# A change to a kernel

A Trainium2 kernel in Tile. Each change is traced through the code before it is run; then its result is given, and at the end why.

## The inputs

The reference program's inputs, by name, type and shape:

~~~text
x: float32 [4, 512, 128, 64]
L0_conv_ln_attn_g: float32 [8192]
L0_conv_ln_attn_b: float32 [8192]
L0_conv_ln_freq_g: float32 [8192]
L0_conv_ln_freq_b: float32 [8192]
L0_conv_ln_time_g: float32 [8192]
L0_conv_ln_time_b: float32 [8192]
L0_conv_Wk: float32 [8192, 64]
L0_conv_Wv: float32 [8192, 64]
L0_conv_Wr: float32 [8192, 64]
L0_conv_Wo: float32 [64, 8192]
L0_conv_w_decay: float32 [64]
L0_conv_freq_W: float32 [64, 64, 3]
L0_conv_freq_b: float32 [64]
L0_conv_time_W: float32 [8192, 1, 3]
L0_conv_time_b: float32 [8192]
L0_conv_time_ln_g: float32 [8192]
L0_conv_time_ln_b: float32 [8192]
L0_conv_ffn_W1: float32 [64, 256]
L0_conv_ffn_b1: float32 [256]
L0_conv_ffn_W2: float32 [256, 64]
L0_conv_ffn_b2: float32 [64]
L1_conv_w_real: float32 [64, 128, 128]
L1_conv_w_imag: float32 [64, 128, 128]
~~~

## The kernel

This version passes the check below. Parts that the changes do not touch are left out, as marked.

~~~python
from contextlib import ExitStack
import numpy as np
import concourse.bass as bass
import concourse.tile as tile
from concourse import mybir
from concourse.masks import make_identity
from concourse._compat import with_exitstack
F32 = mybir.dt.float32
AF = mybir.ActivationFunctionType
ALU = mybir.AluOpType
PSUM = bass.MemoryType.PSUM
DRAM = bass.MemoryType.DRAM
P = 128
T = 512
NF = 128
H = 64
D = NF * H
NCH = D // P
SL = 512
NS = D // SL
NPR = NCH // 2
NT = T // P
S = 64
FF = 4 * H
M = 128
KMA = 25
HALO = KMA // 2
TURN = 16
MODES = np.concatenate([np.arange(0, M, 4), np.arange(2, M, 4), np.arange(1, M, 2)])
IMAG = np.roll(MODES, H)
HALVES = np.arange(D).reshape(-1, 2, 2, 2, H)
HALVES[:, 1] = HALVES[:, 1, :, ::-1].copy()
HALVES = HALVES.reshape(D)
EPS = 1e-5
# ... lines 35 to 60 left out
):
    B = x.shape[0]
    dram = ctx.enter_context(tc.tile_pool(name="dram", bufs=1, space=DRAM))
    x4 = [dram.tile([T, D], F32, tag=f"x4_{b}", name=f"x4_{b}") for b in range(B)]
# ... lines 65 to 67 left out
def layer0(ctx, tc, dram, x, xt, vecs, wkvr, wo, wdec, wconv, fbias, w1, fb1, w2, fb2, x4):
    nc = tc.nc
    B = x.shape[0]
    x2d = [dram.tile([NCH, P, T], F32, tag=f"x2_{b}", name=f"x2_{b}") for b in range(B)]
    tod = [dram.tile([NCH, P, T], F32, tag=f"to_{b}", name=f"to_{b}") for b in range(B)]
    cgd = dram.tile([NCH, 2, P], F32, tag="cgd", name="cgd")
    decay = ctx.enter_context(tc.tile_pool(name="decay", bufs=1))
    fr = ctx.enter_context(tc.tile_pool(name="fr", bufs=3))
    const = ctx.enter_context(tc.tile_pool(name="const", bufs=1))
    bk = ctx.enter_context(tc.tile_pool(name="bk", bufs=2))
    rowp = ctx.enter_context(tc.tile_pool(name="rowp", bufs=1))
    tiny = ctx.enter_context(tc.tile_pool(name="tiny", bufs=2))
    ps_a = ctx.enter_context(tc.tile_pool(name="ps_a", bufs=1, space=PSUM))
    ps_c = ctx.enter_context(tc.tile_pool(name="ps_c", bufs=1, space=PSUM))
    ps_s = ctx.enter_context(tc.tile_pool(name="ps_s", bufs=1, space=PSUM))
    ps_m = ctx.enter_context(tc.tile_pool(name="ps_m", bufs=1, space=PSUM))
    ps_p = ctx.enter_context(tc.tile_pool(name="ps_p", bufs=1, space=PSUM))
    def two(pool, tag):
        return pool.tile([P, 2, SL], F32, tag=tag, name=tag)
    ident = const.tile([P, P], F32, name="ident")
    make_identity(nc, ident)
    mhalf = const.tile([P, NT], F32, name="mhalf")
    nc.gpsimd.memset(mhalf, -0.5)
    ones = const.tile([P, 32], F32, name="ones")
    nc.gpsimd.memset(ones, 1.0)
    pick = const.tile([P, 2], F32, name="pick")
    nc.gpsimd.memset(pick, 0.0)
    for q in range(4):
        nc.gpsimd.memset(pick[32 * q : 32 * q + 1, q % 2 : q % 2 + 1], 1.0 / D)
    onesd = const.tile([P, 1], F32, name="onesd")
    nc.gpsimd.memset(onesd, 1.0 / D)
    def load(name, src):
        t = const.tile(list(src.shape), F32, name=name)
        nc.scalar.dma_start(t, src)
        return t
    vec = load("vec", vecs)
    wc_sb = load("wc_sb", wconv)
    dec = load("dec", wdec)
    fb_sb = load("fb_sb", fbias)
    w1_sb = load("w1_sb", w1)
    fb1_sb = load("fb1_sb", fb1)
    w2_sb = load("w2_sb", w2)
    fb2_sb = load("fb2_sb", fb2)
    sel = const.tile([P, 2, 2, S], F32, name="sel")
    for k in range(2):
        for i in range(2):
            nc.vector.tensor_copy(sel[:, k, i, :], ident[:, k * S : (k + 1) * S])
    nc.scalar.activation(dec, dec, AF.Exp)
    nc.scalar.activation(dec, dec, AF.Exp, scale=-1.0)
    decb = decay.tile([P, T], F32, name="decb")
    nc.vector.tensor_copy(decb, dec.to_broadcast([P, T]))
    cgr = const.tile([P, NPR, H], F32, name="cgr")
    at_one = const.tile([P, 2], F32, name="at_one")
    nc.vector.tensor_reduce(at_one[:, 0:1], ident.rearrange("p (q k) -> p q k", k=32)[:, :, 1], mybir.AxisListType.X, ALU.add)
    nc.vector.tensor_scalar(at_one[:, 1:2], at_one[:, 0:1], -1.0, 1.0, ALU.mult, ALU.add)
    tb_all = vec[:, TB, :]
    fix = vec[:, G3 : B3 + 1, :].rearrange("p k c -> p c k")
    AHEAD = 14
    halves = [slice(0, H), slice(H, P)]
    def neighbours(q, c):
        return (c - 1, q), (c + 1, 1 - q)
    def rows_of(q, d):
        return 1 - q if d < 0 else q
    def prepare():
        both = rowp.tile([P, SL], F32, tag="rg", name="both")[:, 0:P].rearrange("p (k c) -> p k c", k=2)
        pcs = two(ps_c, "c"), two(ps_m, "m")
        for k, v in ((0, G2), (1, B2)):
            for r in range(2):
                for q in range(2):
                    j = r if q == 0 else 1 - r
                    o, src = pcs[r][:, k, 0:NCH], vec[:, v, :]
                    at = slice(2 * q + j, NCH, 4)
                    nc.tensor.matmul(
                        o[:, at], lhsT=wc_sb[:, q, 0:P], rhs=src[:, at], start=q == 0, stop=True,
                        skip_group_check=True,
                    )
                for q in range(2):
                    j = r if q == 0 else 1 - r
                    for d, n in neighbours(q, 0):
                        first, last = 2 * q + j, 2 * q + j + NCH - 4
                        first, last = first + 4 * (first + d < 0), last - 4 * (last + d >= NCH)
                        qn = (first + d) // 2 % 2
                        rs = halves[rows_of(qn, d)]
                        nc.tensor.matmul(
                            pcs[r][halves[n], k, first : last + 1 : 4], lhsT=wc_sb[rs, qn, P:],
                            rhs=vec[rs, v, first + d : last + d + 1 : 4], start=False, stop=True,
                            skip_group_check=True,
                        )
        for r in range(2):
            for q in range(2):
                at = slice(2 * q + (r if q == 0 else 1 - r), NCH, 4)
                nc.vector.tensor_scalar_mul(both[:, 0, at], pcs[r][:, 0, at], -1.0)
                nc.vector.tensor_scalar(both[:, 1, at], pcs[r][:, 1, at], fb_sb, None, ALU.add)
        pg = two(ps_c, "c")
        nc.tensor.transpose(pg[:, 0, 0:P], both.rearrange("p k c -> p (k c)"), ident)
        cgt = rowp.tile([P, SL], F32, tag="state", name="cgt")[:, 0:P]
        nc.vector.tensor_copy(cgt, pg[:, 0, 0:P])
        for k in range(2):
            nc.scalar.dma_start(cgd[:, k, :], cgt[k * NCH : (k + 1) * NCH, :])
        cg4 = cgd.rearrange("(i j) k (h m) -> h j k i m", j=2, h=2)
        for h in range(2):
            for j in range(2):
                q = 32 * (2 * h + j)
                nc.scalar.dma_start(cgr[q : q + 2, :, :], cg4[h, j])
        t012 = rowp.tile([P, SL], F32, tag="rg", name="t012")[:, 0 : 3 * NCH].rearrange("p (k c) -> p k c", k=3)
        t0, t1, t2 = t012[:, 0, :], t012[:, 1, :], t012[:, 2, :]
        nc.vector.tensor_tensor(t0, vec[:, W0, :], vec[:, B3, :], ALU.mult)
        nc.vector.tensor_tensor(t1, vec[:, W1, :], vec[:, B3, :], ALU.mult)
        nc.vector.tensor_tensor(t1, t1, t0, ALU.add)
        nc.vector.tensor_tensor(t2, vec[:, W2, :], vec[:, B3, :], ALU.mult)
        nc.vector.tensor_tensor(t2, t2, t1, ALU.add)
        nc.vector.tensor_tensor(tb_all, vec[:, TB, :], t2, ALU.add)
        for k in (W0, W1, W2):
            nc.vector.tensor_tensor(vec[:, k, :], vec[:, k, :], vec[:, G3, :], ALU.mult)
        nc.vector.tensor_scalar_mul(fix[:, :, 0], t1, -1.0)
        nc.vector.tensor_scalar_mul(fix[:, :, 1], t0, -1.0)
    sums = {}
    def rsqrt(rs, var):
        nc.gpsimd.tensor_scalar(rs, var, EPS, None, ALU.add)
        nc.gpsimd.tensor_tensor(rs, rs, mhalf, ALU.pow)
    def cols(name):
        return tiny.tile([P, NT], F32, tag=name, name=name)
    def spread(ps, col):
        for t in range(NT):
            nc.tensor.matmul(
                ps[:, t * P : (t + 1) * P], lhsT=col[:, t : t + 1].to_broadcast([P, P]), rhs=ident,
                start=True, stop=True,
            )
    def add_up(st, i, pair, squares, first, last):
        for j in range(2):
            for k, src in ((0, pair), (1, squares)):
                q = 2 * j + k
                nc.tensor.matmul(
                    st[32 * q : 32 * q + 32, :], lhsT=ones, rhs=src[:, j, :],
                    start=first, stop=last,
                )
    def finish(st, bank, tag):
        s_sb = rowp.tile([P, SL], F32, tag="s", name="s_sb")
        nc.scalar.copy(s_sb, st)
        yield CHAIN
        pm = bank()
        for t in range(NT):
# ... lines 210 to 213 left out
        me = tiny.tile([P, NT, 2], F32, tag=f"me{tag}", name="me")
        nc.vector.tensor_copy(me.rearrange("p t k -> p (t k)"), pm[:, 0 : 2 * NT])
        return me[:, :, 0], me[:, :, 1]
    def moments(mean, square, tag):
        var, rs, mrs = cols(f"var{tag}"), cols(f"rs{tag}"), cols(f"mrs{tag}")
        nc.vector.tensor_tensor(var, mean, mean, ALU.mult)
        nc.vector.tensor_tensor(var, square, var, ALU.subtract)
        rsqrt(rs, var)
        nc.vector.tensor_tensor(mrs, mean, rs, ALU.mult)
        return rs, mrs
    def rows(bank, a, b, names):
        both = rowp.tile([P, 2, SL], F32, tag=names, name=names)
        for k, col in enumerate((a, b)):
            pb = bank()
            spread(pb, col)
            nc.scalar.copy(both[:, k, :], pb)
            yield CHAIN
        return both[:, 0, :], both[:, 1, :]
    def pair_of(row):
        return row.unsqueeze(1).to_broadcast([P, 2, SL])
    def load_x(b, i):
        xp = fr.tile([P, 2, SL], F32, tag="xp", name="xp")
        nc.sync.dma_start(xp, xt[b, 2 * i : 2 * i + 2].rearrange("c p t -> p c t"))
        return xp
    def spare(tag, n):
        return fr.tile([P, 2, n], F32, tag=tag, name=tag, bufs={"z": 4, "wx": 2}.get(tag, 3))
    def c_bank():
        return two(ps_c, "c")
    def of_a():
        return two(ps_a, "a")[:, 0, :]
    def of_p():
        return ps_p.tile([P, SL], F32, tag="p", name="p")
# ... lines 246 to 253 left out
    free_s = [True]
    feeding = [False]
    held = [False]
    narrowly = set()
    unscanned = [True]
    def project(b):
        pa = two(ps_m, "m") if b == 1 else two(ps_a, "a")
        held[0] = b == 1
        if b == 0:
            psum_w = ps_p.tile([P, SL], F32, tag="p", name="psum_w")
        stt = rowp.tile([P, NT, NS, 6], F32, tag="stt", name="stt")
        def token_major(i, xk):
            s, h = i // 2, i % 2 * 2
            nc.sync.dma_start(
                xk, x[b, h * P : (h + 2) * P, s * SL : (s + 1) * SL].rearrange("(t p) d -> p t d", p=P)
            )
            return xk
        def statistics(i, xk):
            s, h = i // 2, i % 2 * 2
            for t in range(2):
                stats = nc.vector.bn_stats(stt[:, h + t, s, :], xk[:, t, :])
                if b > 1:
                    tc.keep_in_program_order(stats)
        def weights(i):
            if i < NPR:
                w = spare("wx", 4 * S + SL).rearrange("p k n -> p (k n)")[:, 0 : 16 * S]
                w = w.rearrange("p (c s) -> p c s", c=4)
                nc.sync.dma_start(w, wkvr[2 * i : 2 * i + 4, :, 0 : 4 * S].rearrange("c p s -> p c s"))
                for k in range(2):
                    ws[i + k] = w[:, 2 * k : 2 * k + 2, :]
        def scale_weights(i, wq, pinned=False):
            for j in range(2):
                w = wq[:, j, 0 : 3 * S]
                scaled = nc.vector.tensor_scalar_mul(w, w, vec[:, G1, 2 * i + j : 2 * i + j + 1])
                if pinned:
                    tc.keep_in_program_order(scaled)
        ws, xps, xks = {}, {}, {}
        if b > 1:
            weights(0)
            scale_weights(0, ws[0])
            xps[0] = load_x(b, 0)
        for i in range(NPR):
            first, last = i == 0, i == NPR - 1
            if b > 1:
                xks[i] = token_major(i, two(bk, "sq" if i % 2 else "x2"))
                if i % 2 == 0:
                    weights(i + 2)
                if not last:
                    xps[i + 1] = load_x(b, i + 1)
                wq, xp = ws.pop(i), xps.pop(i)
                for k in (i - 2, NPR - 2, NPR - 1) if last else (i - 2,):
                    if k in xks:
                        statistics(k, xks.pop(k))
            else:
                if unscanned[0]:
                    wq, xk = two(fr, "x1")[:, :, 0 : 4 * S + 3], spare("z", SL)
                else:
                    both = spare("wx", 4 * S + SL)
                    wq, xk = both[:, :, 0 : 4 * S], both[:, :, 4 * S :]
                n = 4 * S + 2 * (b == 0)
                nc.sync.dma_start(wq[:, :, 0 : n], wkvr[2 * i : 2 * i + 2, :, 0 : n].rearrange("c p s -> p c s"))
                xp = load_x(b, i)
                statistics(i, token_major(i, xk))
            if b == 0:
                nc.gpsimd.memset(wq[:, :, n:], 1.0)
                for j in range(2):
                    c = 2 * i + j
# ... lines 321 to 327 left out
            elif not last:
                scale_weights(i + 1, ws[i + 1], True)
            for j in range(2):
                for k in range(2):
                    nc.tensor.matmul(
                        pa[:, k, :], lhsT=wq[:, j, k * P : (k + 1) * P], rhs=xp[:, j, :],
                        start=first and j == 0, stop=last and j == 1,
                    )
                yield 1.0
        kvrg = rowp.tile([P, 2, SL], F32, tag="kvrg", name="kvrg")
        nc.scalar.copy(kvrg, pa)
        held[0] = False
        projected[b] = (kvrg, stt, psum_w) if b == 0 else (kvrg, stt)
    def scan(b):
        kvrg, stt, *left = projected.pop(b)
        bank = of_p if b == 1 else of_a
        rs, sq = cols("rs1"), cols("sq1")
        mean = cols("mean1")
        var = cols("var1")
        mv = tiny.tile([P, NT, 2], F32, tag="mv", name="mv")
# ... lines 348 to 352 left out
        nc.vector.tensor_copy(var, mv[:, :, 1])
        rsqrt(rs, var)
        if b == 0:
            psum_w, = left
            w_sb = rowp.tile([P, SL], F32, tag="rg", name="w_sb")
            nc.vector.tensor_copy(w_sb[0 : S + 2, 0 : 4 * S + 3], psum_w[0 : S + 2, 0 : 4 * S + 3])
            twice = rowp.tile([P, SL], F32, tag="state", name="twice")
# ... lines 360 to 373 left out
            gw = sums["gw"] = const.tile([P, 3], F32, name="gw")
            bw = sums["bw"] = const.tile([P, 3], F32, name="bw")
# ... lines 376 to 378 left out
            qo = sums["qo"] = const.tile([P, S + 1], F32, name="qo")
            nc.vector.tensor_copy(qo[S:P, 0:S], pq[S:P, 0:S])
            nc.vector.tensor_scalar_mul(qo[S:P, S:], pq[S:P, S + 2 :], 1.0 / D)
        gw, bw, qo = sums["gw"], sums["bw"], sums["qo"]
        rb, mb = yield from rows(bank, rs, mean, "rm" if b > 1 else "rm3")
        if b == 0:
            kv = two(fr, "x1")
        else:
            kv = spare("wx", 4 * S + SL)[:, :, 0:SL]
        for k in range(2):
# ... lines 389 to 392 left out
            )
            nc.vector.scalar_tensor_tensor(kv[:, k, :], mb, gw[:, k : k + 1], pk, ALU.mult, ALU.add)
            nc.vector.tensor_tensor(kv[:, k, :], kv[:, k, :], rb, ALU.mult)
            yield CHAIN
        pr = bank()
        nc.tensor.matmul(
# ... lines 399 to 401 left out
        rg = rowp.tile([P, SL], F32, tag="rg", name="rg")
        nc.vector.scalar_tensor_tensor(rg, mb, gw[:, 2:3], pr, ALU.mult, ALU.add)
        nc.vector.tensor_tensor(rg, rg, rb, ALU.mult)
        nc.scalar.activation(rg, rg, AF.Sigmoid, bias=bw[:, 2:3])
        nc.vector.tensor_scalar(kv[:, 1, :], kv[:, 1, :], bw[:, 1:2], None, ALU.add)
        nc.vector.scalar_tensor_tensor(kv[:, 0, :], kv[:, 0, :], bw[:, 0:1], kv[:, 1, :], ALU.add, ALU.mult)
        state = rowp.tile([P, SL], F32, tag="state", name="state")
        nc.vector.tensor_tensor_scan(state, decb, kv[:, 0, :], 0.0, ALU.mult, ALU.add)
        rst = rowp.tile([P, SL], F32, tag="rst", name="rst", bufs=2)
        nc.vector.tensor_tensor(rst, rg, state, ALU.mult)
        yield CHAIN
        pq = bank()
        nc.tensor.matmul(pq[S:P, :], lhsT=qo[S:P, 0:S], rhs=rst[S:P, :], start=True, stop=True)
        hs = rowp.tile([P, SL], F32, tag="rg", name="hs")
        nc.vector.scalar_tensor_tensor(hs[S:P, :], kvrg[S:P, 1, :], 2.0, pq[S:P, :], ALU.mult, ALU.add)
        nc.vector.tensor_tensor(hs[S:P, :], hs[S:P, :], rst[S:P, :], ALU.mult)
        yield CHAIN
        pe = bank()
        for t in range(NT):
            tt = slice(t * P, (t + 1) * P)
            nc.tensor.matmul(pe[:, t : t + 1], lhsT=rst[S:P, tt], rhs=qo[S:P, S:], start=True, stop=True)
            nc.tensor.matmul(pe[:, NT + t : NT + t + 1], lhsT=hs[S:P, tt], rhs=onesd[S:P, :], start=True, stop=True)
        mean2 = cols("mean2")
        nc.vector.tensor_tensor(mean2, pe[:, 0:NT], mean, ALU.add)
        nc.vector.tensor_tensor(sq, pe[:, NT : 2 * NT], sq, ALU.add)
        rs, mrs = moments(mean2, sq, 2)
        scanned[b] = rst, rs, mrs
        unscanned[0] = False
        yield CHAIN
    def attend_and_convolve(b):
        rst, rs, mrs = scanned.pop(b)
        rb, mb = yield from rows(of_a, rs, mrs, "rm4" if b == 1 else "rm")
        nc.vector.tensor_scalar(mb, mb, at_one[:, 1:2], at_one[:, 0:1], ALU.mult, ALU.add)
        x1s, zs, ws, waiting = {}, {}, {}, {}
        def attend(i):
            xp = load_x(b, i)
            wo_sb = fr.tile([P, P], F32, tag="wo", name="wo_sb")
            nc.sync.dma_start(wo_sb, wo[:, i, :])
            at = two(ps_a, "a")
            for j in range(2):
                js = slice(j * S, (j + 1) * S)
                nc.tensor.matmul(at[:, j, :], lhsT=wo_sb[js, :], rhs=rst[js, :], start=True, stop=True)
            x1 = x1s[i] = fr.tile([P, 2, SL], F32, tag="x1", name="x1")
            nc.vector.tensor_tensor(x1, at, xp, ALU.add)
            z = fr.tile([P, 2, SL], F32, tag="z", name="z", bufs=4)
            for j in range(2):
                zs[2 * i + j] = z[:, j, :]
            nc.vector.tensor_tensor(z, x1, pair_of(rb), ALU.mult)
        def scaled(i):
            wcs = fr.tile([P, 2, P + H], F32, tag="wcs", name="wcs")
            for j in range(2):
                c = 2 * i + j
                ws[c] = wcs[:, j, :]
                nc.scalar.mul(wcs[:, j, :], wc_sb[:, i % 2, :], vec[:, G2, c : c + 1])
        def convolve(i):
            cv = c_bank() if i % 2 or held[0] else two(ps_m, "m")
            for h in range(2):
                for j in range(2):
                    q = 32 * (2 * h + j)
                    nc.tensor.matmul(
                        cv[h * H : (h + 1) * H, j, :], lhsT=cgr[q : q + 2, i, :], rhs=mb[q : q + 2, :],
                        start=True, stop=False,
                    )
            for j in range(2):
                c = 2 * i + j
                for n, h in neighbours(i % 2, c):
                    if 0 <= n < NCH:
                        rs = halves[rows_of(n // 2 % 2, n - c)]
                        nc.tensor.matmul(
                            cv[halves[h], j, :], lhsT=ws[n][rs, P:], rhs=zs[n][rs, :], start=False, stop=False
                        )
            for j in range(2):
                c = 2 * i + j
                nc.tensor.matmul(cv[:, j, :], lhsT=ws[c][:, 0:P], rhs=zs[c], start=False, stop=True)
            nc.scalar.activation(cv, cv, AF.Gelu_apprx_tanh)
            x2 = two(bk, "x2")
            nc.vector.tensor_tensor(x2, cv, x1s.pop(i), ALU.add)
            nc.gpsimd.dma_start(x2d[b][2 * i : 2 * i + 2].rearrange("c p t -> p c t"), x2)
            sq2 = bk.tile([P, 2, SL], F32, tag="sq", name="sq2")
            nc.scalar.activation(sq2, x2, AF.Square)
            for c in (2 * i - 2, 2 * i - 1):
                zs.pop(c, None)
                ws.pop(c, None)
            if i + 2 < NPR:
                scaled(i + 2)
            waiting[i] = x2, sq2
        for i in range(NPR + 3):
            while begin[attend_and_convolve] < b + (min(i, 3) - 3) / 4:
                yield BLOCKED
            if i < 2:
                scaled(i)
            if i < NPR:
                attend(i)
                yield 1.0
            if 1 < i < NPR + 2:
                convolve(i - 2)
                yield 5.0
            while i == 3 and feeding[0]:
                yield BLOCKED
            if i == 3:
                st = ps_s.tile([P, SL], F32, tag="s", name="st")
                free_s[0] = False
            if i > 2:
                add_up(st, i - 3, *waiting.pop(i - 3), i == 3, i == NPR + 2)
                yield 1.0
            if b == 0 and i >= NPR and i < NPR + 2:
                begin[attend_and_convolve] = b + (0.25 if i == NPR else 0.75)
        begin[attend_and_convolve], free_s[0] = b + 1, True
        mean3, sq3 = yield from finish(st, of_a, 3)
        carried[b] = moments(mean3, sq3, 3)
    def fetch(tag, src, b, i):
        t = bk.tile([P, 2, SL], F32, tag=tag, name=tag, bufs=3 if tag == "kx" else 2)
        nc.sync.dma_start(t, src[b][2 * i : 2 * i + 2].rearrange("c p t -> p c t"))
        return t
    def normed(b, i, x2, xr, rb, mb, pinned=False):
        nc.sync.dma_start(x2, x2d[b][2 * i : 2 * i + 2].rearrange("c p t -> p c t"))
        first = nc.vector.tensor_tensor(xr, x2, pair_of(rb), ALU.mult)
        if pinned:
            tc.keep_in_program_order(first)
        nc.vector.tensor_tensor(xr, xr, pair_of(mb), ALU.subtract)
    def tapped(b, i, xr, to, pinned=False):
        for j in range(2):
            c = slice(2 * i + j, 2 * i + j + 1)
            nc.scalar.activation(
                to[:, j, :], xr[:, j, :], AF.Identity, bias=tb_all[:, c], scale=vec[:, W2, c]
            )
            for k, w in ((1, W1), (2, W0)):
                tap = nc.vector.scalar_tensor_tensor(
                    to[:, j, k:], xr[:, j, : SL - k], vec[:, w, c], to[:, j, k:], ALU.mult, ALU.add
                )
                if pinned and j == 0 and k == 1:
                    tc.keep_in_program_order(tap)
        cc = slice(2 * i, 2 * i + 2)
        nc.gpsimd.tensor_tensor(to[:, :, 0:2], to[:, :, 0:2], fix[:, cc, :], ALU.add)
        nc.gpsimd.dma_start(tod[b][cc].rearrange("c p t -> p c t"), to)
    def convolve_ahead(b, bank):
        rb, mb = yield from rows(bank, *carried[b], "rm3")
        ahead[b] = rb, mb
        for i in range(AHEAD):
            xr = spare("x1", SL)
            normed(b, i, xr, xr, rb, mb, True)
            yield
            tapped(b, i, xr, spare("z", SL), True)
            yield
    def convolve_time(b):
        bank = of_a if b == B - 1 else of_p
        made = AHEAD if b in ahead else 0
        moment = carried.pop(b)
        if made:
            rb, mb = ahead.pop(b)
        else:
            rb, mb = yield from rows(bank, *moment, "rm" if b == B - 1 else "rm3")
        st = bank()
        waiting, added = [], 0
        n = NPR - made
        for k in range(n + 2):
            while waiting and waiting[0][0] == k - 2:
                add_up(st, 0, *waiting.pop(0)[1:], added == 0, added == NPR - 1)
                added += 1
            if k < n:
                if b == B - 1:
                    x2, xr, to, sq = spare("xp", SL), spare("x1", SL), spare("z", SL), two(bk, "sq")
                else:
                    x2 = bk.tile([P, 2, SL], F32, tag="kx", name="x2", bufs=3)
                    xr, to = two(bk, "kd"), bk.tile([P, 2, SL], F32, tag="k3", name="to", bufs=3)
                    sq = bk.tile([P, 2, SL], F32, tag="sq4", name="sq4", bufs=2)
                normed(b, made + k, x2, xr, rb, mb, made > 0 and k < 4)
                tapped(b, made + k, xr, to)
                nc.scalar.activation(sq, to, AF.Square)
                waiting.append((k, to, sq))
                i = k * made // n
                if i != (k + 1) * made // n:
                    to = fetch("kh", tod, b, i)
                    sq = bk.tile([P, 2, SL], F32, tag="mid", name="sq5", bufs=4)
                    nc.scalar.activation(sq, to, AF.Square)
                    waiting.append((k, to, sq))
            yield 7.0 * (NPR + 2) / (n + 2)
        mean, sq = yield from finish(st, bank, 4)
        causal[b] = moments(mean, sq, 4)
    def residual(b, i):
        rb, mb = scale[b]
        x2 = fetch("kx", x2d, b, i)
        to = fetch("kh", tod, b, i)
        d = two(bk, "kd")
        nc.vector.tensor_tensor(d, to, pair_of(rb), ALU.mult)
        nc.vector.tensor_tensor(d, d, pair_of(mb), ALU.subtract)
        return x2, d
    def add_residual(b, i, x2, d):
        x3 = spare("z", SL) if b == B - 1 and i < 2 else bk.tile([P, 2, SL], F32, tag="k3", name="x3", bufs=3)
        for j in range(2):
            c = slice(2 * i + j, 2 * i + j + 1)
            tc.keep_in_program_order(nc.scalar.activation(
                d[:, j, :], d[:, j, :], AF.Identity, bias=vec[:, B4, c], scale=vec[:, G4, c]
            ))
        nc.vector.tensor_tensor(x3, d, x2, ALU.add)
        return x3
    def open_feed(b):
        last = b == B - 1
        scale[b] = yield from rows(of_a if last else of_p, *causal.pop(b), "rm3" if last else "rm4")
        opened[b] = {}
        for i in range(2):
            opened[b][i] = add_residual(b, i, *residual(b, i))
            yield CHAIN
    def feed_forward(b):
        x3s = opened.pop(b)
        mids, x4s, obs, sums2 = {}, {}, {}, {}
        lag = 1 if b + 2 < B else 2
        turn = [0]
        while not free_s[0]:
            yield BLOCKED
        feeding[0] = True
        def unit():
            turn[0] ^= 1
            return two(ps_m, "m") if turn[0] else c_bank()
        def widen(i, q):
            x3 = x3s[i]
            pm = unit()
            for h in range(2):
                for j in range(2):
                    nc.tensor.matmul(
                        pm[halves[j], h, :], lhsT=w1_sb[halves[h], q * H : (q + 1) * H], rhs=x3[halves[h], j, :],
                        start=True, stop=True,
                    )
            mid = mids[i, q] = bk.tile([P, 2, SL], F32, tag="mid", name="mid", bufs=4)
            nc.scalar.activation(mid, pm, AF.Gelu_apprx_tanh, bias=fb1_sb[:, q : q + 1])
        def narrow(i, q):
            if q == 0:
                sums2[i] = of_p(), ps_s.tile([P, SL], F32, tag="s", name="pb")
            mid = mids.pop((i, q))
            for h in range(2):
                for j in range(2):
                    nc.tensor.matmul(
                        sums2[i][j][halves[h], :], lhsT=w2_sb[halves[j], q, :], rhs=mid[halves[j], h, :],
                        start=q == 0, stop=q == 3,
                    )
            if q < 3:
                return
            x3 = x3s.pop(i)
            if lag > 1:
                pair = spare("wx", 4 * S + SL)[:, :, 0:SL]
                x4s[i] = [pair[:, j, :] for j in range(2)]
            else:
                x4s[i] = [bk.tile([P, SL], F32, tag="x4t", name="x4t", bufs=3) for _ in range(2)]
            for j, pa in enumerate(sums2.pop(i)):
                nc.vector.scalar_tensor_tensor(x4s[i][j], pa, fb2_sb, x3[:, j, :], ALU.add, ALU.add)
        def store(i):
            pt = unit()
            for j, x4t in enumerate(x4s.pop(i)):
                for t in range(NT):
                    nc.tensor.transpose(pt[:, j, t * P : (t + 1) * P], x4t[:, t * P : (t + 1) * P], ident)
            s = i // 2
            if i % 2 == 0:
                obs[s] = bk.tile([P, NT, SL], F32, tag="ob", name="ob")
            o = obs[s][:, :, i % 2 * 2 * P : (i % 2 + 1) * 2 * P].rearrange("p t (j w) -> p j t w", j=2)
            pt = pt.rearrange("p j (t w) -> p j t w", t=NT)
            if i % 2:
                for h in range(2):
                    nc.scalar.copy(o[:, :, :, halves[1 - h]], pt[:, :, :, halves[h]])
                nc.gpsimd.dma_start(
                    x4[b][:, s * SL : (s + 1) * SL].rearrange("(t p) d -> p t d", p=P), obs.pop(s)
                )
            else:
                nc.scalar.copy(o, pt)
        early = None
        done = 0.0
        quarter = 2.25 * (NPR + 1) / (NPR + lag)
        widen(0, 0)
        widen(0, 1)
        for i in range(NPR + lag):
            if i >= lag:
                store(i - lag)
            for q in range(4):
                done += quarter
                if i < NPR:
                    if q < 2:
                        widen(i, q + 2)
                    elif i + 1 < NPR:
                        widen(i + 1, q - 2)
                    if i + 2 < NPR and q == 1:
                        coming = residual(b, i + 2)
                    if i + 2 < NPR and q == 3:
                        x3s[i + 2] = add_residual(b, i + 2, *coming)
                    narrow(i, q)
                if q == 3 and b + 2 < B and i > 1:
                    early = early or convolve_ahead(b + 1, lambda: unit()[:, 0, :])
                    next(early, None)
                if q == 3 or narrowly:
                    yield done
                    done = 0.0
        feeding[0] = False
    CHAIN = 6.0
    BLOCKED = -1.0
    def run(b, stages):
        for stage, share in stages:
            for weight in stage(b):
                if weight == CHAIN or stage is attend_and_convolve:
                    narrowly.add((stage, b))
                elif weight != BLOCKED:
                    narrowly.discard((stage, b))
                yield BLOCKED if weight == BLOCKED else weight * share / whole[stage]
            narrowly.discard((stage, b))
    def in_turn(leads, *pairs):
        at, running = [0.0, 0.0], [None, None]
        def step(k):
            n = int(at[k])
            b, *stages = pairs[n][k]
            if running[k] is None:
                first = stages[0][0]
                if first in needed and b not in needed[first]:
                    return False
                running[k] = run(b, stages)
            share = next(running[k], None)
            if share == BLOCKED:
                return False
            if share is None:
                running[k] = None
                at[k] = n + 1.0
            else:
                at[k] = min(at[k] + share, n + 0.999)
            return True
        while min(at) < len(pairs):
            n = int(at[0])
            lead = leads[n] + (leads[n + 1] - leads[n]) * (at[0] - n) if n < len(pairs) else 0.0
            k = 1 if at[1] < at[0] + lead else 0
            if at[k] >= len(pairs) or not step(k):
                step(1 - k)
    def nothing(b):
        yield 1.0
    J, Z, A, C, O, F = project, scan, attend_and_convolve, convolve_time, open_feed, feed_forward
    begin[A] = 0
    needed = {A: scanned, C: carried, O: causal, F: opened}
    whole = {
        J: 2.0 * NPR, Z: 7 * CHAIN, A: 7.0 * NPR + 3 * CHAIN, C: 7.0 * (NPR + 2) + 3 * CHAIN, O: 4 * CHAIN,
        F: 9.0 * (NPR + 1), nothing: 1.0,
    }
    with tc.manual_schedule(engines={nc.tensor.engine}):
# ... lines 738 to 752 left out
def layer1(ctx, tc, x4, wri, dftv, dftd, dfte, idfte, idfto, avg, avgh, out):
    nc = tc.nc
    B = len(x4)
    CG = 4
    G = 2
    dft = ctx.enter_context(tc.tile_pool(name="dft", bufs=1))
    io = ctx.enter_context(tc.tile_pool(name="io", bufs=2))
    const = ctx.enter_context(tc.tile_pool(name="const1", bufs=1))
    spec = ctx.enter_context(tc.tile_pool(name="spec", bufs=1))
    ps = ctx.enter_context(tc.tile_pool(name="ps", bufs=4, space=PSUM))
    def load(pool, eng, name, src):
        t = pool.tile(list(src.shape), F32, name=name)
        eng.dma_start(t, src)
        return t
    dftv_sb = load(dft, nc.sync, "dftv_sb", dftv)
    dftd_sb = load(dft, nc.sync, "dftd_sb", dftd)
    dfte_sb = load(dft, nc.sync, "dfte_sb", dfte)
    idfte_sb = load(const, nc.scalar, "idfte_sb", idfte)
    idfto_sb = load(const, nc.scalar, "idfto_sb", idfto)
    avg_sb = load(const, nc.scalar, "avg_sb", avg)
    avgh_sb = load(const, nc.scalar, "avgh_sb", avgh)
    def bank(tag):
        return ps.tile([P, SL], F32, tag=tag, name=tag)
    def by_c(row):
        return row.rearrange("p (a c l) -> p a l c", c=H, l=2)
    def by_n(row):
        return row.rearrange("p (a l c) -> p a l c", c=H, l=2)
    def evacuate(i, dst, src):
        if i % 2:
            nc.scalar.copy(dst, src)
        else:
            nc.vector.tensor_copy(dst, src)
    def slab(b, s):
        xin = io.tile([P, NT, SL], F32, tag="big", name="xin", bufs=5)
        nc.sync.dma_start(
            xin, x4[b][:, s * SL : (s + 1) * SL].rearrange("(c p) d -> p c d", p=P)
        )
        return xin
    def shifted_slab(b, s):
        xin = io.tile([P, NT, SL], F32, tag="big", name="xin", bufs=5)
        c = slice(s * SL, (s + 1) * SL)
        nc.sync.dma_start(xin[TURN:P, 0, :], x4[b][0 : P - TURN, c])
        nc.sync.dma_start(xin[0:TURN, 0, :], x4[b][T - TURN : T, c])
        nc.sync.dma_start(xin[:, 1:NT, :], x4[b][P - TURN : T - TURN, c].rearrange("(c p) d -> p c d", p=P))
        return xin
    def transform(b, xf):
        for g in range(NS // 2):
            edge = io.tile([P, SL], F32, tag="edge", name="edge")
            uv, ev, pf = [], [], []
            for k in range(2):
                s = 2 * g + k
                c = slice(s * SL, (s + 1) * SL)
                xin = shifted_slab(b, s)
                ends = xin[0 : 2 * TURN, 0, :]
# ... lines 807 to 810 left out
                u = io.tile([P, 2, SL], F32, tag="uv0", name="u")
                v = io.tile([P, 2, SL], F32, tag="uv1", name="v")
                nc.vector.tensor_tensor(v, xin[:, 0:2, :], xin[:, 2:4, :], ALU.subtract)
                nc.vector.tensor_tensor(u, xin[:, 0:2, :], xin[:, 2:4, :], ALU.add)
                t = io.tile([P, 2, SL], F32, tag="ev", name="ev")
# ... lines 816 to 820 left out
            for k in range(2):
                for i in range(2):
                    for r in range(2):
                        h = 1 - r
                        nc.tensor.matmul(
                            pf[k][r][h * H : (h + 1) * H, :], lhsT=dftd_sb[:, i, r, :], rhs=uv[k][:, i, :],
                            start=(i == 0), stop=False,
                        )
            for k in range(2):
                for i in range(2):
                    for r in range(2):
                        q = r * H + i * H // 2
                        nc.tensor.matmul(
                            pf[k][r][q : q + H // 2, :], lhsT=dftv_sb[:, i, r, :], rhs=ev[k][:, i, :],
                            start=True, stop=False,
                        )
            for k in range(2):
                for r in range(2):
                    at = slice(k * H + 32 * r, k * H + 32 * r + 2 * TURN)
                    for h in range(2):
                        hs = slice(h * H, (h + 1) * H)
                        nc.tensor.matmul(
                            pf[k][r][hs, :], lhsT=dfte_sb[at, hs], rhs=edge[at, :] if k + r else first,
                            start=False, stop=True,
                        )
            for k in range(2):
# ... lines 847 to 849 left out
    def mix(xf):
        xc = xf.rearrange("p b r (a c l) -> p b r a c l", c=H, l=2)
        for g in range(H // CG):
            w = io.tile([P, CG, 2, 2, M], F32, tag="big", name="w", bufs=5)
            nc.sync.dma_start(w, wri[:, g * CG : (g + 1) * CG, :, :, :])
            w4 = w[:, :, 1, 0, :].rearrange("p c (n i m) -> p c n i m", n=2, i=2)[:, :, :, 0, :]
            for t in (w4, w[:, :, 1, 1, 0:H]):
                nc.gpsimd.tensor_scalar(t, t, -1.0, 0.0, ALU.mult, ALU.add)
            for q in range(CG // 2):
                c0 = g * CG + 2 * q
                py = [bank("b"), bank("b")]
                for r in range(2):
                    for j in range(2):
                        o = py[r][:, j * G * NF : (j + 1) * G * NF]
                        nc.tensor.matmul(
                            o, lhsT=w[:, 2 * q + j, 0, r, :], rhs=xc[:, :, 0, :, c0 + j, :], start=True,
                            stop=False,
                        )
                        nc.tensor.matmul(
                            o, lhsT=w[:, 2 * q + j, 1, r, :], rhs=xc[:, :, 1, :, c0 + j, :],
                            start=False, stop=True,
                        )
                for r in range(2):
# ... lines 873 to 878 left out
    def invert(b, xf):
        halves = {}
        def waves(s):
            c = slice(s * SL, (s + 1) * SL)
            ev, od = [bank("a"), bank("a")], [bank("a"), bank("a")]
            for h in range(2):
# ... lines 885 to 888 left out
            even = io.tile([P, 2, SL], F32, tag="ev", name="even")
            two = io.tile([P, SL], F32, tag="even", name="two")
# ... lines 891 to 894 left out
            for i in range(2):
                pm = io.tile([P, 2, SL], F32, tag=f"uv{i}", name="pm")
# ... lines 897 to 899 left out
        def trends(s):
            c = slice(s * SL, (s + 1) * SL)
            xin = slab(b, s)
            halo = io.tile([P, SL], F32, tag="edge", name="halo")
# ... lines 904 to 925 left out
    with tc.manual_schedule(engines={nc.tensor.engine}):
        for b0 in range(0, B, G):
            xf = spec.tile([P, G, 2, D], F32, tag="xf", name="xf")
# ... lines 929 to 938 left out
    around = np.zeros((T, T))
# ... lines 940 to 946 left out
    at = np.concatenate([np.arange(T - TURN, T), np.arange(TURN)])
# ... lines 948 to 956 left out
    tiles = [slice(i * P, (i + 1) * P) for i in range(NT)]
# ... lines 958 to 960 left out
        at = [t for t in range(s.start - HALO, s.start) if t >= 0]
# ... lines 962 to 974 left out
    def cols(v):
        return v[HALVES].reshape(NCH, P).T
# ... lines 977 to 1013 left out
def kernel(**inputs):
# ... lines 1015 to 1020 left out
    args = [nc.dram_tensor(f"in_{n}", v.shape, F32, kind="ExternalInput").ap() for n, v in arrays.items()]
    args.append(nc.dram_tensor("out_0", (x.shape[0], T, D), F32, kind="ExternalOutput").ap())
# ... lines 1023 to 1027 left out
~~~

## The check

Each version is built for the chip and then run in the instruction-level simulator with its race detector on. The run must end, and the outputs must be finite and agree with the reference within bounds. A version can fail by a data race, a semaphore race, a deadlock, NaN or inf, wrong values, a read of memory that it has not written, or a refusal by the build. The simulator fills memory that was never written with NaN and refuses most reads of bytes that still belong to an earlier tile. Tile gives a tile its slot at its first write; tiles of one tag take their slots in the order in which the code first writes them, while other ready work may be reordered; a deadlock over slots is found when the kernel is built.

## Change 1, to the kernel above

~~~diff
--- before.py
+++ after.py
@@ -116,7 +116,9 @@
     nc.scalar.activation(dec, dec, AF.Exp, scale=-1.0)
     decb = decay.tile([P, T], F32, name="decb")
     nc.vector.tensor_copy(decb, dec.to_broadcast([P, T]))
-    cgr = const.tile([P, NPR, H], F32, name="cgr")
+    cgs = [const.tile([P, P], F32, name=f"cg{k}") for k in range(3)]
+    for cg in cgs:
+        nc.gpsimd.memset(cg, 0.0)
     at_one = const.tile([P, 2], F32, name="at_one")
     nc.vector.tensor_reduce(at_one[:, 0:1], ident.rearrange("p (q k) -> p q k", k=32)[:, :, 1], mybir.AxisListType.X, ALU.add)
     nc.vector.tensor_scalar(at_one[:, 1:2], at_one[:, 0:1], -1.0, 1.0, ALU.mult, ALU.add)
@@ -164,11 +166,6 @@
         nc.vector.tensor_copy(cgt, pg[:, 0, 0:P])
         for k in range(2):
             nc.scalar.dma_start(cgd[:, k, :], cgt[k * NCH : (k + 1) * NCH, :])
-        cg4 = cgd.rearrange("(i j) k (h m) -> h j k i m", j=2, h=2)
-        for h in range(2):
-            for j in range(2):
-                q = 32 * (2 * h + j)
-                nc.scalar.dma_start(cgr[q : q + 2, :, :], cg4[h, j])
         t012 = rowp.tile([P, SL], F32, tag="rg", name="t012")[:, 0 : 3 * NCH].rearrange("p (k c) -> p k c", k=3)
         t0, t1, t2 = t012[:, 0, :], t012[:, 1, :], t012[:, 2, :]
         nc.vector.tensor_tensor(t0, vec[:, W0, :], vec[:, B3, :], ALU.mult)
@@ -432,15 +429,17 @@
         rst, rs, mrs = scanned.pop(b)
         rb, mb = yield from rows(of_a, rs, mrs, "rm4" if b == 1 else "rm")
         nc.vector.tensor_scalar(mb, mb, at_one[:, 1:2], at_one[:, 0:1], ALU.mult, ALU.add)
-        x1s, zs, ws, waiting = {}, {}, {}, {}
+        x1s, zs, ws, cvs, waiting = {}, {}, {}, {}, {}
         def attend(i):
             xp = load_x(b, i)
             wo_sb = fr.tile([P, P], F32, tag="wo", name="wo_sb")
             nc.sync.dma_start(wo_sb, wo[:, i, :])
             at = two(ps_a, "a")
             for j in range(2):
-                js = slice(j * S, (j + 1) * S)
-                nc.tensor.matmul(at[:, j, :], lhsT=wo_sb[js, :], rhs=rst[js, :], start=True, stop=True)
+                for hs in halves:
+                    nc.tensor.matmul(
+                        at[hs, j, :], lhsT=wo_sb[halves[j], hs], rhs=rst[halves[j], :], start=True, stop=True
+                    )
             x1 = x1s[i] = fr.tile([P, 2, SL], F32, tag="x1", name="x1")
             nc.vector.tensor_tensor(x1, at, xp, ALU.add)
             z = fr.tile([P, 2, SL], F32, tag="z", name="z", bufs=4)
@@ -448,19 +447,21 @@
                 zs[2 * i + j] = z[:, j, :]
             nc.vector.tensor_tensor(z, x1, pair_of(rb), ALU.mult)
         def scaled(i):
+            for j in range(2):
+                at = H * (j ^ i % 2)
+                nc.sync.dma_start(cgs[i % 3][at : at + 2, :], cgd[2 * i + j])
             wcs = fr.tile([P, 2, P + H], F32, tag="wcs", name="wcs")
             for j in range(2):
                 c = 2 * i + j
                 ws[c] = wcs[:, j, :]
                 nc.scalar.mul(wcs[:, j, :], wc_sb[:, i % 2, :], vec[:, G2, c : c + 1])
-        def convolve(i):
-            cv = c_bank() if i % 2 or held[0] else two(ps_m, "m")
-            for h in range(2):
-                for j in range(2):
-                    q = 32 * (2 * h + j)
+        def around(i):
+            cv = cvs[i] = c_bank() if i % 2 or held[0] else two(ps_m, "m")
+            for j in range(2):
+                rs = halves[j ^ i % 2]
+                for hs in halves:
                     nc.tensor.matmul(
-                        cv[h * H : (h + 1) * H, j, :], lhsT=cgr[q : q + 2, i, :], rhs=mb[q : q + 2, :],
-                        start=True, stop=False,
+                        cv[hs, j, :], lhsT=cgs[i % 3][rs, hs], rhs=mb[rs, :], start=True, stop=False
                     )
             for j in range(2):
                 c = 2 * i + j
@@ -470,6 +471,8 @@
                         nc.tensor.matmul(
                             cv[halves[h], j, :], lhsT=ws[n][rs, P:], rhs=zs[n][rs, :], start=False, stop=False
                         )
+        def convolve(i):
+            cv = cvs.pop(i)
             for j in range(2):
                 c = 2 * i + j
                 nc.tensor.matmul(cv[:, j, :], lhsT=ws[c][:, 0:P], rhs=zs[c], start=False, stop=True)
@@ -488,22 +491,24 @@
         for i in range(NPR + 3):
             while begin[attend_and_convolve] < b + (min(i, 3) - 3) / 4:
                 yield BLOCKED
-            if i < 2:
-                scaled(i)
-            if i < NPR:
-                attend(i)
-                yield 1.0
-            if 1 < i < NPR + 2:
-                convolve(i - 2)
-                yield 5.0
             while i == 3 and feeding[0]:
                 yield BLOCKED
             if i == 3:
                 st = ps_s.tile([P, SL], F32, tag="s", name="st")
                 free_s[0] = False
+            if i < 2:
+                scaled(i)
+            if i < NPR:
+                attend(i)
+            if 1 < i < NPR + 2:
+                around(i - 2)
+            if b and i > 3:
+                yield 3.0
             if i > 2:
                 add_up(st, i - 3, *waiting.pop(i - 3), i == 3, i == NPR + 2)
-                yield 1.0
+            if 1 < i < NPR + 2:
+                convolve(i - 2)
+            yield 4.0 if b and i > 3 else 7.0
             if b == 0 and i >= NPR and i < NPR + 2:
                 begin[attend_and_convolve] = b + (0.25 if i == NPR else 0.75)
         begin[attend_and_convolve], free_s[0] = b + 1, True
~~~

### Trace

1. The hunks in order.
- Hunk 1: `cgr` [P, NPR, H] goes; three tiles `cgs` [P, P] named `cg0..cg2` in `const` come, each zeroed by `nc.gpsimd.memset`.
- Hunk 2: the four DMAs `cgd` → `cgr` leave `prepare`.
- Hunk 3: new dict `cvs`; each `attend` matmul into `at` (ps_a "a") splits by output half `hs`.
- Hunk 4: `scaled(i)` gains two `nc.sync` DMAs `cgd[2i+j]` → `cgs[i % 3]`; the first two matmul groups of `convolve` become `around`, with K=64 operands `cgs[i % 3][rs, hs]` and `mb[rs, :]`.
- Hunk 5: `convolve` pops `cv` from `cvs`.
- Hunk 6: the loop is reordered: `st` first, then scaled, attend, around, a yield of 3.0, `add_up`, `convolve`, a yield.

2. Constants: NCH = 64, NPR = 32, S = H = 64. `cgr` held 32·64·4 = 8192 bytes per partition, `cgs` holds 3·512 = 1536, so SBUF use falls. The names differ, so each tile has its own tag. In Python `%` binds tighter than `^`, so `j ^ i % 2` is `j ^ (i % 2)`.

3. Are the values of the correction term the same? `cgd[c]` is [2, P]: k = 0, 1 by m. The old product for chunk c = 2i+j, half h, was the sum over k of `cgd[c, k, h·64+m]` · `mb[q+k]`. `at_one[:, 0]` is 1 at partitions 1, 33, 65, 97, so after the `tensor_scalar` `mb` is 1 there and mrs elsewhere.
- i = 0: j = 0 goes to partitions 0:2 of cg0, j = 1 to 64:66. `around(0)` reads `halves[0]` for j = 0 and `halves[1]` for j = 1.
- i = 1: j = 0 goes to 64:66 of cg1, read through `halves[0 ^ 1]`; j = 1 to 0:2.
- i = 31: buffer 1, odd, as i = 1.
Row 0 or 64 meets mrs, row 1 or 65 meets 1. Only rows 0, 1, 64, 65 are ever written by DMA; the other 124 keep the memset's zero. `mb` is written on all 128 partitions by `nc.scalar.copy(both[:, k, :], pb)` and is finite, so zero rows add zero. The sum matches the old one.

4. Is `cgd` written before the first read? The writes `nc.scalar.dma_start(cgd[:, k, :], ...)` stay in `prepare`; the call of `prepare` is in left-out lines 738 to 752. `cgd` is a `dram.tile`, tracked like `x2d`, so the sync-queue read gets a wait on the write. The printed `prepare` also fills `tb_all` and `fix`, and only constants feed it; the removed block carried the waits of the `cgr` loads, and these now sit on the new loads.

5. Is a `cgs` buffer overwritten early? Trace order: trip 0 scaled(0); trip 1 scaled(1); trip 2 around(0), convolve(0) → scaled(2); trip 3 around(1), convolve(1) → scaled(3) writes cg0, whose reader around(0) was traced on trip 2. In general scaled(n+2) follows around(n) and overwrites the buffer of n−1, already read; cg of n+1 is untouched. The last is scaled(31) in convolve(29), by `if i + 2 < NPR`.

6. Two batches overlap through `begin`, so the shared `cgs` needs a cross check. For b = 0, `begin` becomes 0.25 at the end of trip 32 and 0.75 at the end of trip 33. For b = 1 the gate is 0.25, 0.5, 0.75, 1 for trips 0, 1, 2, 3.
- Trip 0 of b = 1 may run after trip 32 of b = 0: scaled(0) writes cg0. Chunk pair 30 uses 30 % 3 = cg0 and around(30) ran on trip 32, already traced.
- Trip 1 of b = 1 needs 0.5, so waits for the end of trip 33: scaled(1) writes cg1, and around(31) (cg1) was traced on trip 33.
The assignment to `begin` comes after the trip's final yield, so after both `around` and `convolve`. No clobber.

7. PSUM flags in `cv`. Each [P, 2, SL] tile is two banks, j selects the bank. `start=True` with `cv[hs, j, :]` writes 64 partitions; the Trainium skill, "PSUM — Partial Sum Buffer", says the clear covers the bank only on the quadrants written, so the second half does not clear the first. All four (hs, j) starts come before the `start=False` matmuls, which then accumulate. In `attend` each (hs, j) is a single full group, with values equal to the unsplit product.

8. Row tiles into one bank. The same page warns that unordered TensorE writes from different row tiles of one tiling mode into one bank × quadrant collide. In `attend`, bank j is written only from rows `halves[j]`. In `around` the start matmuls of bank j use rows `j ^ i%2`. The neighbour matmuls, i = 2 (c = 4, 5): for c = 4, n = 3: qn = 1, d < 0, rows_of = 0; n = 5: qn = 0, d > 0, rows 0. For c = 5, n = 4: qn = 0, d < 0, rows 1; n = 6: qn = 1, d > 0, rows 1. So even i gives rows j. For i = 1: c = 2, n = 1: rows 1, n = 3: rows 1; c = 3, n = 2: rows 0, n = 4: rows 0. Odd i gives `j ^ 1`. The new start matmuls share the row tile of the neighbour writes in the same bank. Operands start at partition 0 or 64 for both `lhsT` and `rhs`, legal tile positions.
Across tiles: `at` (ps_a), `cv` (ps_c or ps_m) and `st` (ps_s) are separate live tiles in separate banks.

9. The new yield leaves `cv` open, with one slot in ps_c and one in ps_m. Can another stage take "c" or "m" between `around` and `convolve`? That would queue its matmul on TensorE ahead of the matmul that frees the slot: a deadlock.
- `feed_forward` uses `unit()`. Trip 3 blocks on `feeding[0]`, then sets `free_s[0] = False`, and `feed_forward` loops on `while not free_s[0]` before any `unit()`. The yield is under `b and i > 3`, inside that window. Trip 2 has no yield between around(0) and convolve(0).
- `project(1)` takes "m" with `held[0]`; it precedes scan(1) and so attend for b = 1, and b = 0 has no middle yield.
- project for b > 1 takes "a", not "c" or "m"; the pairing is in left-out lines. scan, convolve_time and open_feed use `of_a` or `of_p`.

10. SBUF tags across the yields. The old code yielded after attend, after convolve and after add_up. The new middle yield holds x1 of i−2, i−1, i (3 slots), as the old yield after attend did. It comes before `add_up`, so `x2`, `sq2` of i−3 are pending, one each of 2 slots; the old yield after convolve held two each. In-trip, `add_up(i-3)` now precedes `convolve(i-2)`, so `waiting[i-3]` from the previous trip exists: trip 3 pops 0, trip 34 pops 31.

11. Weights per trip total 7.0 (3 + 4, or 7) over 35 trips, 245 against the old 32 + 160 + 32 = 224 and `whole` 7·32 + 18. `at[k]` is capped at n + 0.999, so only the interleave shifts. The block on `feeding` now precedes attend(3), holding fewer tiles. With the shift, b = 1 trips 0 to 2 still meet the same gates, and x1 at trip 2 of b = 1 finds b = 0's tiles all popped. How the shifted interleave meets shared tags such as "x1" and "z" in other stages depends on left-out lines.

12. No fault was found in the printed lines. The riskiest new access is the reload of `cgs[i % 3]` across batches, closed by the `begin` gate; the open `cv` is closed by `free_s[0] = False`. A slot deadlock from the changed interleave remains possible. The forecast is a pass.

Verdict before the run: it passes the check (chance of passing: 80 in 100).

### Result

The version passed the check.

## Why change 1 passed

A near version failed with a data race:

~~~text
PsumBankConflict: PSUM bank conflict (core 0): PE WRITE(c_1138) and the earlier PE WRITE(c_1138) both use PSUM bank 2, partitions 64-95, and nothing orders them: the earlier instruction is PE instruction #330 and engine PE is only synchronized with PE instructions through #320. PSUM collision: two Tensor Engine matmuls from different row tiles (stationary operands at SBUF partitions 0 and 64, tiling mode 64x64) write the same PSUM bank quadrant (partitions 64-127 and 64-127) without ordering. The PE array runs different row tiles of one tiling mode concurrently; on trn2 this is NRT error 1004 (PSUM_COLLISION) at 4 or more fp32 columns per matmul and silently wrong sums at 1-2 columns.
[cut]
~~~

From that version to this one:

~~~diff
--- before.py
+++ after.py
@@ -449,5 +449,6 @@
         def scaled(i):
             for j in range(2):
-                nc.sync.dma_start(cgs[i % 3][j * H : j * H + 2, :], cgd[2 * i + j])
+                at = H * (j ^ i % 2)
+                nc.sync.dma_start(cgs[i % 3][at : at + 2, :], cgd[2 * i + j])
             wcs = fr.tile([P, 2, P + H], F32, tag="wcs", name="wcs")
             for j in range(2):
@@ -458,8 +459,8 @@
             cv = cvs[i] = c_bank() if i % 2 or held[0] else two(ps_m, "m")
             for j in range(2):
+                rs = halves[j ^ i % 2]
                 for hs in halves:
                     nc.tensor.matmul(
-                        cv[hs, j, :], lhsT=cgs[i % 3][halves[j], hs], rhs=mb[halves[j], :],
-                        start=True, stop=False,
+                        cv[hs, j, :], lhsT=cgs[i % 3][rs, hs], rhs=mb[rs, :], start=True, stop=False
                     )
             for j in range(2):
~~~

The weak place was the start matmuls in `around`. They now take 64 rows of `cgs[i % 3]` and `mb`, so they run in the same 64x64 tiling as the neighbour matmuls `lhsT=ws[n][rs, P:]` that follow into the same bank `cv[.., j, :]`. The deciding rule is in the Trainium skill, "PSUM — Partial Sum Buffer", and the message repeats it: matmuls from different row tiles of one tiling mode must not write one bank and quadrant unordered.

By `rows_of`, the neighbour writes into bank j use rows `halves[j]` for even i and `halves[j ^ 1]` for odd i. The near version always started from `halves[j]`. At i = 1, j = 0 its start into `cv[halves[1], 0, :]` used partition 0, and neighbour n = 1 wrote the same partitions from partition 64. That is likely the pair in the message: tile `c_1138` (odd i takes `c_bank()`), partitions 0 and 64, output 64-127.

`rs = halves[j ^ i % 2]` puts the start on the neighbours' row tile, and `at = H * (j ^ i % 2)` loads the data there. The neighbour lines also stand in the original kernel, where the starts were 2-row `cgr[q : q + 2, i, :]`, likely another tiling mode. The chip: not run.

The trace in hindsight. Step 8 decided it: recounted, even i gives rows j and odd i gives `j ^ 1`, matching the start matmuls, which is the very pairing the near version broke. Step 4 rested on the left-out call of `prepare`; steps 9 and 11 rested on the left-out pairing of stages. The result settles those doubts for this build and simulator run: no slot deadlock from the shifted interleave and no early read of `cgd`. Step 8 passed over the closing `lhsT=ws[c][:, 0:P]` matmul into the same banks; it uses the full array, and the run raised no conflict there.

To carry over. When a change gives a matmul the same partial tiling as other matmuls that write its PSUM bank, list the operands' start partition for every writer of each bank and quadrant, for even and odd trips alike. Check that the load places the weights on the rows the matmul then reads.
